# A change to a kernel

A Trainium2 kernel in raw Bass. Each change is traced through the code before it is run; then its result is given, and at the end why.

## The inputs

From the reference program:

~~~python
kernel_name = 'mk_gps_d1_gnn_r8_58dd70'
~~~

The reference program's inputs, by name, type and shape:

~~~text
x: float32 [1250, 1024]
src: int32 [40000]
dst: int32 [40000]
edge_weight: float32 [40000]
L0_gnn_W: float32 [1024, 1024]
L0_gnn_b: float32 [1024]
L0_mix_W_qkv: float32 [1024, 3072]
L0_mix_b_qkv: float32 [3072]
L0_mix_W_proj: float32 [1024, 1024]
L0_mix_b_proj: float32 [1024]
L0_ffn_router_weight: float32 [8, 1024]
L0_ffn_ff_pre_act_weight: float32 [8, 512, 1024]
L0_ffn_gate_weight: float32 [8, 512, 1024]
L0_ffn_ff_post_act_weight: float32 [8, 1024, 512]
~~~

## The kernel

This version passes the check below. Parts that the changes do not touch are left out, as marked.

~~~python
from contextlib import ExitStack, contextmanager
import concourse.bass as bass
from concourse import mybir
F32 = mybir.dt.float32
FR = mybir.dt.float32r
BF16 = mybir.dt.bfloat16
I32 = mybir.dt.int32
ALU = mybir.AluOpType
ACT = mybir.ActivationFunctionType
X = mybir.AxisListType.X
T = 1250
TT = 125
NT = T // TT
D = 1024
HC = D // 128
SC = 512
NG = 8
HG = 2
PAIRS = 4
KVW = 129
AW = 130
QCUT = [0, 418, 834, 1250]
UNITS = 2 * NT + 3 * PAIRS
NE = 40000
EC = NE // TT
BC = 8
EB = BC * TT
NBLK = EC // BC
BPG = NBLK // HG
NB = NT * NT
CHUNK = 128
CG = 4
NCH = -(-((NE + NB * (CHUNK - 1)) // CHUNK) // 8) * 8
NGR = NCH // CG
GT0 = 3
GL = (NGR - 2) // (2 * NT - GT0) // 2
BW = 129
MAGIC = 1.5 * 2.0**23
NX = 8
DFF = 512
FC = DFF // 128
CAP = 391
CAPR = CAP + 1
CA = CAPR // 4
EPS = 1.1920929e-07
LNEPS = 1e-05
class Count:
    def __init__(self, engine, sem):
        self.engine, self.sem, self.n = engine, sem, 0
    def then(self, instruction):
        instruction.then_inc(self.sem, 1)
        self.n = self.n + 1
        self.engine.wait_ge(self.sem, self.n)
    @contextmanager
    def loop(self, it, times, per):
        start = self.n
        self.n = start + it * per
        self.used = 0
        before = self.n
        inner = Body(self, before, per)
        yield inner
        assert inner.k == per, f"the body raises its semaphore {inner.k} times"
        self.n = start + times * per
class Body:
    def __init__(self, count, base, per):
        self.count, self.base, self.k = count, base, 0
    def then(self, instruction):
        instruction.then_inc(self.count.sem, 1)
        self.k += 1
        self.count.engine.wait_ge(self.count.sem, self.base + self.k)
def build(nc, x, edges_n, edges_c, w_c, wmain, bqkv, bg, wr_t, wpre, wgate, wpost, out, debug=None):
    with ExitStack() as ctx:
        names = [0]
        def at(off, shape, dt, name):
            t = nc.alloc_sbuf_tensor_at(name, shape, dt, offset=BASE + off)
            size = 4 if dt != BF16 else 2
            for n in shape[1:]:
                size *= n
            assert BASE + off + size <= nc.sbuf_usable_end, (name, BASE + off + size - nc.sbuf_usable_end)
            return t
        def sem(name):
            return ctx.enter_context(nc.semaphore(name))
        def dram(name, shape, dt=F32):
            return nc.dram_tensor(name, shape, dt).ap()
        BASE = -(-nc.sbuf_base // 32) * 32
        A = 0
        SL = A + 81920
        RAW = SL + 32768
        WR = RAW + 16384
        RR = WR + NB * BW * 4 + 16
        RR = -(-RR // 32) * 32
        xt_hi = at(A, [128, HC, T], FR, "xt_hi")
        xt_lo = at(A + 40000, [128, HC, T], FR, "xt_lo")
        s0_hi = at(SL, [128, 8, SC], FR, "s0_hi")
        s0_lo = at(SL + 16384, [128, 8, SC], FR, "s0_lo")
        raw = at(RAW, [128, 8, SC], F32, "raw")
# ... lines 97 to 127 left out
        def take(nbytes):
            nonlocal o
            r = o
            o += -(-nbytes // 32) * 32
            return r
# ... lines 133 to 152 left out
        CST = o
# ... lines 154 to 156 left out
        RECO = o
        rec = at(take(EC * 16), [TT, EC, 4], F32, "rec")
        PKO = o
# ... lines 160 to 163 left out
        EBO = o
# ... lines 165 to 167 left out
        ohs = at(CST + 10752, [128, 2, CG, 128], F32, "ohs")
        assert NCH * 16 <= 6656 and CST + 14848 <= PKO
        mvt = at(EBO, [128, 2, CG, 128], F32, "mvt")
        y_hi = at(A, [TT, NT, D], FR, "y_hi")
# ... lines 172 to 183 left out
        MW = TT * NT * (NT + 1) // 2
# ... lines 185 to 206 left out
        P = ctx.enter_context(nc.psum_tensor("P", [128, 8, 512], F32))
# ... lines 208 to 261 left out
        ohd_ok = sem("ohd_ok")
        ohs_ok = sem("ohs_ok")
        mv_ok = sem("mv_ok")
        adj_sum = sem("adj_sum")
# ... lines 266 to 318 left out
        MOE = 8 * NG
# ... lines 320 to 333 left out
        def _(sp):
            def load_group(g, first=False):
                for p in range(4):
                    if not first:
                        sp.wait_ge(lo_ok, g * 8 + 2 * p - 6)
                    sp.dma_start(raw[:, 2 * p:2 * p + 2, :], wm_v[:, g, 2 * p:2 * p + 2, :]).then_inc(raw_in[p], 16)
            for c in range(2):
                sp.dma_start(xin[:, c, :], x_v[:, c, :]).then_inc(x_in[c], 16)
            load_group(0, first=True)
            with sp.Fori(1, NT // 2) as it:
                for c in range(2):
                    sp.wait_ge(tr_done, it * 2 + c - 1)
                    sp.dma_start(xin[:, c, :], x_v[:, it * 2 + c, :]).then_inc(x_in[c], 16)
            with sp.Fori(0, HG) as cg:
                for k in range(1, 4):
                    load_group(cg * 3 + k)
# ... lines 350 to 353 left out
            for g in range(2):
                with sp.Fori(0, NT // 2) as it:
                    for c in range(2):
                        sp.wait_ge(g_evac, it * 2 + (g * NT + c + 1))
# ... lines 358 to 367 left out
            for c in range(2):
                sp.dma_start(xt2[:, c, :], x_v[:, c, :]).then_inc(res_in[c], 16)
                sp.dma_start(at2[:, c, :], att_v[:, c, :]).then_inc(res_in[c], 16)
            with sp.Fori(0, NT // 2 - 1) as it:
                for c in range(2):
                    sp.wait_ge(x2_ok, it * 2 + c + 1)
# ... lines 374 to 389 left out
            def load_moe(e, k, src):
                for p in range(4):
                    sp.wait_ge(lo_ok, e * 24 + (MOE + 8 * k + 2 * p - 6))
                    sp.dma_start(raw[:, 2 * p:2 * p + 2, :], src[:, 2 * p:2 * p + 2, :]).then_inc(raw_in[p], 16)
# ... lines 394 to 398 left out
            load_moe(0, 2, wpost[:, 0, :, :])
            with sp.Fori(0, NX - 1) as e:
                load_moe(e + 1, 0, wpre[:, e + 1, :, :])
                sp.wait_ge(etr, e * 8 + 8)
# ... lines 403 to 424 left out
        def _(act):
# ... lines 426 to 429 left out
            act.dma_start(bkt_d.rearrange("(p c) -> p c", p=TT), bkt[:, :]).then_inc(bkt_st, 16)
            def split_hi(g, dst, first=False, src=None):
                for s in range(8):
                    act.wait_ge(raw_in[s // 2], g * 16 + 16)
                    if not first:
                        act.wait_ge(w_used, g * 8 + (s - 7))
                    act.copy(dst[:, s, :], raw[:, s, :]).then_inc(hi_ok, 1)
            split_hi(0, s0_hi, first=True)
            with act.Fori(0, NT // 2) as it:
                for c in range(2):
                    act.wait_ge(var_ok, it * 2 + (c + 1))
                    act.activation(rstd[:, 0:1], rstd[:, 1:2], ACT.Sqrt).then_inc(std_ok, 1)
                    act.wait_ge(tr_done, it * 2 + (c + 1))
                    act.copy(xt_hi[:, :, bass.ds(it * 250 + c * TT, TT)].rearrange("p (b h) t -> p b h t", b=2),
                             P[:, 2 * c:2 * c + 2, 0:500].rearrange("p b (h t) -> p b h t", h=4)).then_inc(hi_x, 1)
            act.wait_ge(gstep, 2)
            act.dma_start(hist_d.rearrange("(a b) -> a b", a=NT), hist10[:, :]).then_inc(hist_st, 16)
            act.wait_ge(hist_st, 16)
            act.dma_start(hist[:, :], hist_d.rearrange("(p o) -> p o", o=1)).then_inc(hist_in, 16)
            act.wait_ge(bkt_st, 16)
            act.wait_ge(gstep, 6)
            def load_rows(cg, b):
                act.wait_ge(br_free, cg * BPG + (b + 1))
                act.dma_start(br[:, b % 2, :],
                              bkt_d[bass.ds(cg * (BPG * EB) + b * EB, EB)].partition_broadcast(NB)).then_inc(br_in[b % 2], 16)
            with act.Fori(0, HG) as cg:
                act.wait_ge(bias_free, cg + 1)
                for k in range(2):
                    act.dma_start(bkv[:, k, :], bqkv[bass.ds(cg * SC + (k + 1) * D, SC)].partition_broadcast(TT)).then_inc(bias_in, 16)
                act.dma_start(bq[:, :], bqkv[bass.ds(cg * SC, SC)].rearrange("(j p) -> p j", p=128),
                              allow_slow_non_contiguous=True).then_inc(bias_in, 16)
                for i in range(NT):
                    act.wait_ge(kv_evac, cg * 20 + (i + 1))
                    if i >= 2:
                        act.wait_ge(phik_ok, cg * NT + (i - 1))
                    act.activation(e_b[0:TT, i % 2, :], t_b[0:TT, i % 2, :], ACT.Exp).then_inc(act_step, 1)
                    act.activation(t_b[0:TT, i % 2, :], t_b[0:TT, i % 2, :], ACT.Relu).then_inc(er, 1)
                    if i == NT - 2:
                        split_hi(cg * 3 + 1, s0_hi)
                load_rows(cg, 0)
                for i in range(NT):
                    if i >= 2:
                        load_rows(cg, i - 1)
                    if i == NT - 2:
                        split_hi(cg * 3 + 2, s0_hi)
                act.wait_ge(phik_ok, cg * NT + NT)
                act.wait_ge(bias_in, cg * 48 + 48)
                for q in range(3 * PAIRS):
                    j, n = q // 3, QCUT[q % 3 + 1] - QCUT[q % 3]
                    if q == 3 * PAIRS - 1:
                        split_hi(cg * 3 + 3, s0_hi)
                    act.wait_ge(proj, cg * UNITS + (2 * NT + q + 1))
                    if q >= 2:
                        act.wait_ge(phiq_ok, cg * 12 + (q - 1))
                    act.activation(e_b[:, q % 2, 0:n], P[:, q % 4, 0:n], ACT.Exp, bias=bq[:, j:j + 1]).then_inc(act_step, 1)
                    act.activation(t_b[:, q % 2, 0:n], P[:, q % 4, 0:n], ACT.Relu, bias=bq[:, j:j + 1]).then_inc(q_evac, 1)
                    if q + 9 < BPG:
                        load_rows(cg, q + 9)
            def weighted(p, n):
                for c in range(CG):
                    if c % 2 == 0:
                        act.wait_ge(ohd_ok, n * 2 + (1 + c // 2))
                        act.copy(mvt[:, p, c:c + 2, TT:TT + 2], rl[:, bass.ds(n * CG + c, 2), 2:4]).then_inc(act_step, 1)
                    act.activation(mvt[:, p, c, 0:TT], ohd[:, p, c, 0:TT], ACT.Copy,
                                   scale=rl[:, bass.ds(n * CG + c, 1), 2]).then_inc(mv_ok, 1)
            act.wait_ge(phiq_ok, 24)
            for n in range(2 * NT):
                act.wait_ge(proj, HG * UNITS + n + 1)
                if n >= 2:
                    act.wait_ge(y_st[n % 2], 16 * (n // 2))
                act.copy(t_b[0:TT, n % 2, :], P[0:TT, n % 4, :]).then_inc(g_evac, 1)
                if n == GT0 - 1:
                    for p in range(2):
                        weighted(p, p)
                if n >= GT0:
                    with act.Fori(0, GL) as it:
                        for p in range(2):
                            weighted(p, it * 2 + (2 * GL * (n - GT0) + 2 + p))
                if n == NT - 2:
                    split_hi(7, s0_hi)
            zv = ein_d.rearrange("(p r) (h n) -> p (r h) n", p=128 - 16, h=2)
            act.dma_start(zv, zero[0:112, None, :].broadcast_to([112, NX * CAPR // 112 * 2, SC])).then_inc(ein_zero, 16)
            act.wait_ge(nrm_ok, 1)
            act.activation(nrm[:, :, :], nrm[:, :, :], ACT.Sqrt).then_inc(nrm_sq, 1)
            act.wait_ge(nsc_ok, 1)
            act.wait_ge(w_used, 8 * NG)
            for j in range(NT):
                act.wait_ge(y_in[j % 4], 16 * (j // 4 + 1))
                act.activation(y_hi[:, j, :], yraw[:, j % 4, :], ACT.Copy, scale=nsc[:, 0, j:j + 1]).then_inc(yh_ok, 1)
            def adj_hi(i, h):
                act.copy(w_hi[:, 5 * h:5 * h + 5, :],
                         adj[:, bass.ds(i * (NT * BW) + h * (5 * BW), 5 * BW)].rearrange("p (j c) -> p j c", c=BW)[:, :, 0:TT]).then_inc(wh_ok, 1)
            for h in range(2):
                adj_hi(0, h)
            with act.Fori(0, NT) as i:
                act.wait_ge(var2, i + 1)
                act.activation(rstd[:, 0:1], rstd[:, 1:2], ACT.Sqrt).then_inc(std2, 1)
            with act.Fori(0, NT // 2) as it:
                for c in range(2):
                    act.wait_ge(tr2, it * 2 + (c + 1))
                    act.copy(h2t[:, c, :, :].rearrange("p (b h) t -> p b (h t)", b=2), P[:, 2 * c:2 * c + 2, 0:500]).then_inc(h2t_ok, 1)
            act.wait_ge(dmax_ok, 1)
            act.activation(small["pr"][:, :, :], small["pr"][:, :, :], ACT.Exp).then_inc(exp_ok, 1)
            with act.Fori(0, NT // 2) as it:
                for c in range(2):
                    act.wait_ge(vb_mm, it * 2 + (c + 1))
                    act.copy(vb[:, :, bass.ds(it * 250 + c * TT, TT)].rearrange("p (b e) t -> p b e t", b=2),
                             P[0:TT, 2 * c:2 * c + 2, 0:500].rearrange("p b (e t) -> p b e t", e=4)).then_inc(vb_ok, 1)
            def split_moe(e, k, dst):
                for s in range(8):
                    act.wait_ge(raw_in[s // 2], e * 48 + 16 * (NG + k + 1))
                    if k == 0:
                        act.wait_ge(w_used, e * 24 + (MOE - 24 + s + 1 + 0))
                    else:
                        act.wait_ge(w_used, e * 24 + (MOE - 24 + 8 * k + s + 1))
                    act.copy(dst[:, s, :], raw[:, s, :]).then_inc(hi_ok, 1)
            def ex_split_hi(e1):
                for h in range(HC):
                    act.wait_ge(etr, e1 * 8 + (h + 1))
                    act.copy(ex_hi[:, h, :], P[:, h % 2, 0:CAPR]).then_inc(exh, 1)
            act.wait_ge(lg_evac, NT)
            act.wait_ge(vb_mm, NT)
            split_moe(0, 0, s0_hi)
            act.wait_ge(ein_st, 16 * 2 * NT)
            act.wait_ge(cs_mm, NX)
            split_moe(0, 1, s1_hi)
            split_moe(0, 2, s2_hi)
            ex_split_hi(0)
            def swiglu(e):
                for m in range(FC):
                    act.wait_ge(pg_mm, e * FC + (m + 1))
                    if m >= 2:
                        act.wait_ge(gf_ok, e * FC + (m - 1))
                    act.activation(sg[:, m % 2, :], P[:, 4 + m % 2, 0:CAPR], ACT.Silu).then_inc(sg_ok, 1)
                    act.wait_ge(gf_ok, e * FC + (m + 1))
                    act.copy(g_hi[:, m, :], gf[:, m % 2, :]).then_inc(gh_ok, 1)
            def results(e):
                for u in range(0, 8, 2):
                    act.wait_ge(dn_mm, e * 8 + (u + 1))
                    act.wait_ge(eo_st[u % 4], e * 32 + 16 * (u // 4))
                    act.copy(eo[:, u % 4, :], P[0:CA, 6 + u % 2, :]).then_inc(eo_ok, 1)
            with act.Fori(0, NX - 1) as e:
                swiglu(e)
                split_moe(e + 1, 0, s0_hi)
                split_moe(e + 1, 1, s1_hi)
                ex_split_hi(e + 1)
# ... lines 576 to 579 left out
        def _(pool):
# ... lines 581 to 607 left out
            for c in range(2):
                pool.wait_ge(scat[c], 16)
            with pool.Fori(0, NBLK // 2) as it:
                for c in range(2):
                    pool.wait_ge(rs_ok, it * 2 + (c + 1))
# ... lines 613 to 620 left out
            pool.dma_start(rl[:, :, :], rec_d.rearrange("(p k) f -> p k f", p=128)).then_inc(rl_in, 16)
            with pool.Fori(0, NT // 2) as it:
                for c in range(2):
                    pool.wait_ge(res_in[c], it * 32 + 32)
# ... lines 625 to 651 left out
        def _(dve):
            v = nc.vector
            steps = Count(dve, dve_step)
            def floor_div(dst, src, by, add=0.0):
                steps.then(v.tensor_scalar(dst, src, 1.0 / by, add / by - 0.498, ALU.mult, ALU.add))
                steps.then(v.tensor_scalar(dst, dst, MAGIC, MAGIC, ALU.add, ALU.subtract))
# ... lines 658 to 672 left out
            def split_lo(g, hi, lo):
                for s in range(8):
                    dve.wait_ge(hi_ok, g * 8 + (s + 1))
                    v.tensor_tensor(lo[:, s, :], raw[:, s, :], hi[:, s, :].bitcast(F32), ALU.subtract).then_inc(lo_ok, 1)
            def normalize(st, src, dst, var, std, n):
                for h in range(2):
                    ins = v.bn_stats(stats[:, h, :], src[:, h * SC:(h + 1) * SC])
                st.then(ins)
                v.memset(rstd[:, 0:1], 0.0)
                st.then(v.bn_aggr(mv[:, :], stats[:, :, :]))
                v.tensor_scalar(rstd[:, 1:2], mv[:, 1:2], LNEPS, None, ALU.add).then_inc(var, 1)
                dve.wait_ge(std, n)
                st.then(v.reciprocal(rstd[:, 0:1], rstd[:, 0:1]))
                return v.tensor_scalar(dst, src, mv[:, 0:1], rstd[:, 0:1], ALU.subtract, ALU.mult)
            with dve.Fori(0, NT // 2) as it, steps.loop(it, NT // 2, 6) as st:
                for c in range(2):
                    dve.wait_ge(x_in[c], it * 16 + 16)
# ... lines 690 to 692 left out
                    v.tensor_tensor(xt_lo[:, :, sl].rearrange("p (b h) t -> p b h t", b=2),
                                    P[:, 2 * c:2 * c + 2, 0:500].rearrange("p b (h t) -> p b h t", h=4),
                                    xt_hi[:, :, sl].bitcast(F32).rearrange("p (b h) t -> p b h t", b=2),
                                    ALU.subtract).then_inc(lo_x, 1)
            split_lo(0, s0_hi, s0_lo)
            dve.wait_ge(graph_mm, 1)
            steps.then(v.tensor_tensor(hq[:, :, :], P[0:80, 7, 0:80].rearrange("p (a b) -> p a b", a=8), mask80[:, :, :], ALU.mult))
# ... lines 700 to 718 left out
            def places(cg, b, st):
                dve.wait_ge(br_in[b % 2], cg * (8 * BPG) + 16 * (b // 2 + 1))
                v.tensor_scalar(oht[:, :], br[:, b % 2, :], iotap[0:NB, 0:1], None, ALU.is_equal).then_inc(br_free, 1)
                dve.wait_ge(br_free, cg * BPG + (b + 3))
                dve.wait_ge(graph_mm, cg * BPG + (GM0 + b))
                st.then(v.tensor_tensor_scan(sm[:, :], oht[:, :], oht[:, :], carry[:, 0:1], ALU.add, ALU.max))
                st.then(v.tensor_copy(carry[:, :], sm[:, EB - 1:EB]))
                v.scalar_tensor_tensor(out=sm[:, :], in0=sm[:, :], scalar=base1[:, 0:1], in1=oht[:, :],
                                       op0=ALU.add, op1=ALU.mult).then_inc(sm_ok, 1)
            def records(cg, b, st):
                c = b % 2
                dve.wait_ge(graph_mm, cg * BPG + (GM0 + b + 1))
                pos = P[0:TT, 7, 256:256 + BC]
                st.then(v.tensor_scalar(pk[:, 0, :], pos, 1.0 / CHUNK, -0.498, ALU.mult, ALU.add))
                st.then(v.tensor_scalar(pk[:, 0, :], pk[:, 0, :], MAGIC, MAGIC, ALU.add, ALU.subtract))
                st.then(v.scalar_tensor_tensor(out=pk[:, 1, :], in0=pk[:, 0, :], scalar=-float(CHUNK), in1=pos,
                                               op0=ALU.mult, op1=ALU.add))
                dve.wait_ge(scat[c], cg * (8 * BPG * BC) + (16 + 16 * BC * (b // 2)))
                st.then(v.scalar_tensor_tensor(out=idx[:, c, :], in0=pk[:, 1, :], scalar=float(NCH), in1=pk[:, 0, :],
                                               op0=ALU.mult, op1=ALU.add))
                v.tensor_copy(rs[:, c, :, :], rec[:, bass.ds(cg * (BPG * BC) + b * BC, BC), :]).then_inc(rs_ok, 1)
            def attention(cg, j, st):
                for gg in range(5):
# ... lines 742 to 746 left out
                    st.then(v.reciprocal(z, z))
                    if gg == 0 and j >= 2:
                        dve.wait_ge(sa_st[j % 2], cg * 32 + 16)
                    for t in range(2):
# ... lines 751 to 753 left out
                    ins.then_inc(at_evac, 1)
            with dve.Fori(0, HG) as cg, steps.loop(cg, HG, 2 * BPG + 4 * BPG + 2 * 20) as st:
                dve.wait_ge(bias_in, cg * 48 + 48)
                for i in range(NT):
# ... lines 758 to 765 left out
                    if i == NT - 2:
                        split_lo(cg * 3 + 1, s0_hi, s0_lo)
                for i in range(NT):
                    dve.wait_ge(proj, cg * UNITS + (NT + i + 1))
# ... lines 770 to 772 left out
                                    bkv[:, 1, :].rearrange("p (j c) -> p j c", j=PAIRS), ALU.add).then_inc(kv_evac, 1)
                    if i == 0:
                        dve.wait_ge(er, cg * NT + NT)
                        v.scalar_tensor_tensor(out=phik[:, NT - 1, :], in0=e_b[0:TT, (NT - 1) % 2, :], scalar=1.0,
                                               in1=t_b[0:TT, (NT - 1) % 2, :], op0=ALU.min, op1=ALU.add).then_inc(phik_ok, 1)
                    if i >= 2:
                        if i >= 3:
                            records(cg, i - 3, st)
                        places(cg, i - 2, st)
                    if i == NT - 2:
                        split_lo(cg * 3 + 2, s0_hi, s0_lo)
                dve.wait_ge(kv_mm, cg * NT + NT)
                for h in range(2):
                    for a in range(2):
                        r = slice(64 * a, 64 * a + 64)
                        src = P[r, 4 + h, 0:2 * KVW].rearrange("p (j c) -> p j c", j=2)
                        v.tensor_copy(kvblk[r, 2 * h:2 * h + 2, 64 * a:64 * a + 64], src[:, :, 64 * a:64 * a + 64]).then_inc(kvblk_ok, 1)
                        v.tensor_copy(kvblk[r, 2 * h:2 * h + 2, 128 + a:129 + a], src[:, :, 128:129]).then_inc(kvblk_ok, 1)
                for q in range(3 * PAIRS):
                    j, a = q // 3, QCUT[q % 3]
                    n = QCUT[q % 3 + 1] - a
                    if q == 3 * PAIRS - 1:
                        split_lo(cg * 3 + 3, s0_hi, s0_lo)
                    dve.wait_ge(q_evac, cg * 12 + (q + 1))
                    if q % 3 == 0 and j >= 2:
                        dve.wait_ge(at_mm, cg * 20 + 5 * (j - 1))
                    ins = v.scalar_tensor_tensor(out=phiq[:, j % 2, a:a + n], in0=e_b[:, q % 2, 0:n], scalar=1.0,
                                                 in1=t_b[:, q % 2, 0:n], op0=ALU.min, op1=ALU.add)
                    ins.then_inc(phiq_ok, 1)
                    records(cg, q + 7, st)
                    places(cg, q + 8, st)
                    if q % 3 == 0 and j >= 1:
                        attention(cg, j - 1, st)
                records(cg, BPG - 1, st)
                attention(cg, PAIRS - 1, st)
                for c in range(2):
                    dve.wait_ge(sa_st[c], cg * 32 + 32)
                v.memset(mv[:, :], 0.0).then_inc(bias_free, 1)
            step = NB * BW // 4
            for k in range(4):
                v.memset(adj[:, k * step:(k + 1) * step], 0.0)
            v.memset(rstd[:, 0:1], 0.0).then_inc(adj_sum, 2 * CG)
            dve.wait_ge(rl_in, 16)
            def one_hots(p, n, k):
                a, oh, done = ((1, ohd, ohd_ok), (0, ohs, ohs_ok))[k // 2]
                h = k % 2
                v.tensor_tensor(oh[:, p, 2 * h:2 * h + 2, 0:TT], iota[:, None, :].broadcast_to([128, 2, TT]),
                                rl[:, bass.ds(n * CG + 2 * h, 2), a:a + 1].broadcast_to([128, 2, TT]), ALU.is_equal).then_inc(done, 1)
            def offsets(n):
                return nc.values_load_multi_w_load_instructions(offs[0:1, bass.ds(n * CG, 2 * CG)], engines=[dve.engine],
                                                                min_val=0, max_val=(NB - 1) * BW)[1]
            def add_blocks(p, n, at_, more=True):
                dve.wait_ge(ch_mm, n + 1)
                for c in range(CG):
                    blk = adj[:, bass.ds(at_[CG * p + c], BW)]
                    dve.wait_ge(adj_sum, n * CG + (2 * CG + c))
                    v.tensor_tensor(blk, blk, P[0:TT, 4 + 2 * p + c // 2, (c % 2) * BW:(c % 2 + 1) * BW], ALU.add).then_inc(adj_sum, 1)
                    if more:
                        one_hots(p, n + 2, c)
            for p in range(2):
                for k in range(4):
                    one_hots(p, p, k)
            for k in range(2 * NT - GT0):
                if k + GT0 == NT - 1:
                    split_lo(7, s0_hi, s0_lo)
                with dve.Fori(0, GL) as it:
                    at_ = offsets(it * 2 + 2 * GL * k)
                    for p in range(2):
                        add_blocks(p, it * 2 + (2 * GL * k + p), at_)
            at_ = offsets(NGR - 2)
            for p in range(2):
                add_blocks(p, NGR - 2 + p, at_, more=False)
            dve.wait_ge(adj_sum, NCH + 2 * CG)
            a4 = adj[:, :].rearrange("p (d s c) -> p d s c", d=NT, s=NT)
            v.tensor_reduce(nrm[:, 0, :], a4[:, :, :, TT].rearrange("p d s -> p s d"), X, ALU.add)
            v.tensor_reduce(nrm[:, 1, :], a4[:, :, :, TT + 1].rearrange("p d s -> p s d"), X, ALU.add)
            v.tensor_reduce(nrm[:, 2, :], a4[:, :, :, TT + 2], X, ALU.add)
            steps.then(v.tensor_reduce(nrm[:, 3, :], a4[:, :, :, TT + 3], X, ALU.add))
            for k in range(4):
                ins = v.tensor_scalar(nrm[:, k, :], nrm[:, k, :], 1.0 if k % 2 else 1e-30, None, ALU.max)
            ins.then_inc(nrm_ok, 1)
            dve.wait_ge(nrm_sq, 1)
            for k in range(2):
                steps.then(v.tensor_tensor(nsc[:, k, :], nrm[:, 2 * k, :], nrm[:, 2 * k + 1, :], ALU.mult))
            v.reciprocal(nsc[:, :, :], nsc[:, :, :]).then_inc(nsc_ok, 1)
            dve.wait_ge(nsc_ok, 1)
            for j in range(NT):
                dve.wait_ge(yh_ok, j + 1)
                v.scalar_tensor_tensor(out=y_lo[:, j, :], in0=yraw[:, j % 4, :], scalar=nsc[:, 0, j:j + 1],
                                       in1=y_hi[:, j, :].bitcast(F32), op0=ALU.mult, op1=ALU.subtract).then_inc(yl_ok, 1)
            def adj_lo(i, h, k):
                dve.wait_ge(wh_ok, k)
                v.tensor_tensor(w_lo[:, 5 * h:5 * h + 5, :],
                                adj[:, bass.ds(i * (NT * BW) + h * (5 * BW), 5 * BW)].rearrange("p (j c) -> p j c", c=BW)[:, :, 0:TT],
                                w_hi[:, 5 * h:5 * h + 5, :].bitcast(F32), ALU.subtract).then_inc(wl_ok, 1)
            for h in range(2):
                adj_lo(0, h, h + 1)
            def adj_hi_dve(i, h, k):
                dve.wait_ge(wh_free, k)
                v.tensor_copy(w_hi[:, 5 * h:5 * h + 5, :],
                              adj[:, bass.ds(i * (NT * BW) + h * (5 * BW), 5 * BW)].rearrange("p (j c) -> p j c", c=BW)[:, :, 0:TT]).then_inc(wh_ok, 1)
            dve.wait_ge(bg_in, 16)
            def residual(i, c, n_res, st):
                dve.wait_ge(agg_mm, n_res)
                st.then(v.scalar_tensor_tensor(out=gt2[:, c, :], in0=P[0:TT, 2 * c:2 * c + 2, :].rearrange("p b n -> p (b n)"),
                                               scalar=nsc[:, 1, bass.ds(i, 1)], in1=bgb[:, :], op0=ALU.mult, op1=ALU.add))
                dve.wait_ge(res_ok, n_res)
                v.scalar_tensor_tensor(out=xt2[:, c, :], in0=gt2[:, c, :], scalar=0.0, in1=xt2[:, c, :],
                                       op0=ALU.max, op1=ALU.add).then_inc(x2_ok, 1)
                dve.wait_ge(x2_ok, n_res)
                normalize(st, xt2[:, c, :], at2[:, c, :], var2, std2, n_res).then_inc(h2_ok, 1)
            with dve.Fori(0, NT // 2 - 1) as it, steps.loop(it, NT // 2 - 1, 8) as st:
                for c in range(2):
                    for h in range(2):
                        adj_hi_dve(it * 2 + (c + 1), h, it * 4 + (2 * c + h + 1))
                        adj_lo(it * 2 + (c + 1), h, it * 4 + (2 * c + h + 3))
                    residual(it * 2 + c, c, it * 2 + (c + 1), st)
            for h in range(2):
                adj_hi_dve(NT - 1, h, 2 * (NT - 2) + h + 1)
                adj_lo(NT - 1, h, 2 * (NT - 1) + h + 1)
            for c in range(2):
                residual(NT - 2 + c, c, NT - 1 + c, steps)
            s = small
            with dve.Fori(0, NT // 2) as it:
                for c in range(2):
                    dve.wait_ge(lg_mm, it * 2 + (c + 1))
                    v.tensor_copy(s["lg"][:, bass.ds(it * 2 + c, 1), :], P[0:TT, 4 + c, None, 0:NX]).then_inc(lg_evac, 1)
            dve.wait_ge(lg_evac, NT)
            def per_token(a):
                return a[:, :, None].broadcast_to([TT, NT, NX])
            def per_expert(a):
                return a[:, None, :].broadcast_to([TT, NT, NX])
# ... lines 905 to 927 left out
            for w, oh in (("wk1", "ohe1"), ("wk2", "ohe2")):
                steps.then(v.tensor_tensor(s["cand"][:, :, :], s[oh][:, :, :], per_token(s[w]), ALU.mult))
                steps.then(v.tensor_tensor(s["v"][:, :, :], s["v"][:, :, :], s["cand"][:, :, :], ALU.add))
            with dve.Fori(0, NT // 2) as it:
                for c in range(2):
                    for h in range(2):
# ... lines 934 to 939 left out
            dve.wait_ge(vb_ok, NT)
            with dve.Fori(0, NX // 2) as it:
                for c in range(2):
                    e = it * 2 + c
# ... lines 944 to 983 left out
            def ex_split_lo(e1):
                for h in range(HC):
                    dve.wait_ge(exh, e1 * 8 + (h + 1))
                    v.tensor_tensor(ex_lo[:, h, :], P[:, h % 2, 0:CAPR], ex_hi[:, h, :].bitcast(F32), ALU.subtract).then_inc(exl, 1)
            def moe_lo(e, k, hi, lo):
                for q in range(8):
                    dve.wait_ge(hi_ok, e * 24 + (MOE + 8 * k + q + 1))
                    v.tensor_tensor(lo[:, q, :], raw[:, q, :], hi[:, q, :].bitcast(F32), ALU.subtract).then_inc(lo_ok, 1)
            def swiglu(e, st):
                for m in range(FC):
                    dve.wait_ge(sg_ok, e * FC + (m + 1))
                    v.tensor_tensor(gf[:, m % 2, :], sg[:, m % 2, :], P[:, 2 + m % 2, 0:CAPR], ALU.mult).then_inc(gf_ok, 1)
                    dve.wait_ge(gh_ok, e * FC + (m + 1))
                    v.tensor_tensor(g_lo[:, m, :], gf[:, m % 2, :], g_hi[:, m, :].bitcast(F32), ALU.subtract).then_inc(gl_ok, 1)
            def results(e):
                for u in range(8):
                    dve.wait_ge(dn_mm, e * 8 + (u + 1))
                    if u >= 4:
                        dve.wait_ge(eo_st[u % 4], e * 32 + 16)
                    v.tensor_copy(eo[:, u % 4, :], P[0:CA, 6 + u % 2, :]).then_inc(eo_ok, 1)
                for c in range(4):
                    dve.wait_ge(eo_st[c], e * 32 + 32)
            moe_lo(0, 0, s0_hi, s0_lo)
            dve.wait_ge(ein_st, 16 * 2 * NT)
            dve.wait_ge(cs_mm, NX)
            moe_lo(0, 1, s1_hi, s1_lo)
            moe_lo(0, 2, s2_hi, s2_lo)
            ex_split_lo(0)
            with dve.Fori(0, NX - 1) as e:
                swiglu(e, None)
                moe_lo(e + 1, 0, s0_hi, s0_lo)
                moe_lo(e + 1, 1, s1_hi, s1_lo)
                ex_split_lo(e + 1)
                results(e)
                moe_lo(e + 1, 2, s2_hi, s2_lo)
            swiglu(NX - 1, None)
            results(NX - 1)
            for i in range(NT):
                c = i % 2
                dve.wait_ge(g1_in[c], 32 * (i // 2 + 1))
                dve.wait_ge(x2_in[c], 16 * (i // 2 + 1))
                steps.then(v.scalar_tensor_tensor(out=x2t[:, c, :], in0=r1t[:, c, :], scalar=s["wk1"][:, i:i + 1], in1=x2t[:, c, :],
                                                  op0=ALU.mult, op1=ALU.add))
                v.scalar_tensor_tensor(out=x2t[:, c, :], in0=r2t[:, c, :], scalar=s["wk2"][:, i:i + 1], in1=x2t[:, c, :],
                                       op0=ALU.mult, op1=ALU.add).then_inc(o_ok, 1)
        @block.tensor
        def _(pe):
            mm = nc.tensor.matmul
            def three(out, lh, ll, rh, rl_, first, last):
                mm(out, lh, rh, start=first, stop=False)
                mm(out, lh, rl_, start=False, stop=False)
                return mm(out, ll, rh, start=False, stop=last)
            pe.wait_ge(const_ok, 9)
            with pe.Fori(0, NT // 2) as it:
                for c in range(2):
                    pe.wait_ge(xn_ok, it * 2 + (c + 1))
                    for h in range(HC):
                        ins = nc.tensor.transpose(P[:, 2 * c + h // 4, (h % 4) * TT:(h % 4 + 1) * TT],
                                                  xin[:, c, h * 128:(h + 1) * 128], ident[0:TT, 0:TT])
                    ins.then_inc(tr_done, 1)
                    pe.wait_ge(lo_x, it * 2 + (c + 1))
            pe.wait_ge(ohb_ok, 2)
            for k in range(EC // 8):
                ins = mm(P[0:80, 7, 0:80], oh_d[:, 8 * k:8 * k + 8, :].rearrange("p a b -> p (a b)"),
                         oh_s[:, 8 * k:8 * k + 8, :].rearrange("p a b -> p (a b)"), start=(k == 0), stop=(k == EC // 8 - 1))
            ins.then_inc(graph_mm, 1)
            pe.wait_ge(gstep, 1)
            mm(P[0:NT, 7, 128:128 + NT], sel80[:, :], hs[:, :], start=True, stop=True).then_inc(graph_mm, 1)
            pe.wait_ge(gstep, 3)
            mm(P[0:NB, 7, 160:161], upper[:, :], nch[:, 0:1], start=True, stop=True).then_inc(graph_mm, 1)
            pe.wait_ge(gstep, 4)
            mm(P[0:1, 6, 0:NCH], ones[0:NB, 0:1], ge[:, :], start=True, stop=True).then_inc(graph_mm, 1)
            pe.wait_ge(gstep, 6)
            def positions(cg, b):
                pe.wait_ge(sm_ok, cg * BPG + (b + 1))
                for c in range(BC):
                    ins = mm(P[0:TT, 7, 256 + c:257 + c], sm[:, c * TT:(c + 1) * TT], ones[0:NB, 0:1], start=True, stop=True)
                ins.then_inc(graph_mm, 1)
            def row_tile(out, i, g, first, last):
                for s in range(8):
                    if first:
                        pe.wait_ge(lo_ok, g * 8 + (s + 1))
                    ins = three(out, xt_hi[:, s, i * TT:(i + 1) * TT], xt_lo[:, s, i * TT:(i + 1) * TT],
                                s0_hi[:, s, :], s0_lo[:, s, :], s == 0, s == 7)
                    if last and s < 7:
                        ins.then_inc(w_used, 1)
                return ins
            def kv_tile(cg, i):
                pe.wait_ge(kv_evac, cg * 20 + (NT + i + 1))
                pe.wait_ge(phik_ok, cg * NT + (i + 1))
                if i == 0:
                    pe.wait_ge(at_evac, cg * 20 + 1)
                for j in range(PAIRS):
                    ins = mm(P[:, 4 + j // 2, (j % 2) * KVW:(j % 2 + 1) * KVW], phik[:, i, j * 128:(j + 1) * 128],
                             vt[:, i % 2, j, :], start=(i == 0 and j % 2 == 0), stop=(i == NT - 1), skip_group_check=True)
                ins.then_inc(kv_mm, 1)
            def attend(cg, j):
                pe.wait_ge(phiq_ok, cg * 12 + 3 * (j + 1))
                if j == 0:
                    pe.wait_ge(kvblk_ok, cg * 8 + 8)
                for gg in range(5):
                    u = 5 * j + gg
                    if u >= 2:
                        pe.wait_ge(at_evac, cg * 20 + u)
                    for t in range(2):
                        i = 2 * gg + t
                        ins = mm(P[0:TT, 4 + u % 2, t * AW:(t + 1) * AW], phiq[:, j % 2, i * TT:(i + 1) * TT],
                                 kvblk[:, j, :], start=True, stop=True)
                    ins.then_inc(at_mm, 1)
            with pe.Fori(0, HG) as cg:
                for i in range(NT):
                    if i >= 4:
                        pe.wait_ge(kv_evac, cg * 20 + (i - 3))
                    ins = row_tile(P[0:TT, i % 4, :], i, cg * 3, i == 0, i == NT - 1)
                    ins.then_inc(proj, 1)
                    if i == NT - 1:
                        pe.wait_ge(proj, cg * UNITS + (i + 1))
                        pe.nop().then_inc(w_used, 1)
                for i in range(NT):
                    pe.wait_ge(kv_evac, cg * 20 + (NT + i - 3))
                    ins = row_tile(P[0:TT, (NT + i) % 4, :], i, cg * 3 + 1, i == 0, i == NT - 1)
                    ins.then_inc(proj, 1)
                    if i == NT - 1:
                        pe.wait_ge(proj, cg * UNITS + (NT + i + 1))
                        pe.nop().then_inc(w_used, 1)
                    if i >= 1:
                        kv_tile(cg, i - 1)
                    if i >= 3:
                        positions(cg, i - 3)
                kv_tile(cg, NT - 1)
                for q in range(3 * PAIRS):
                    j, a = q // 3, QCUT[q % 3]
                    n = QCUT[q % 3 + 1] - a
                    if q < 4:
                        pe.wait_ge(kv_evac, cg * 20 + (2 * NT - 3 + q))
                    else:
                        pe.wait_ge(q_evac, cg * 12 + (q - 3))
                    for s in range(8):
                        if q == 0:
                            pe.wait_ge(lo_ok, cg * 24 + (16 + s + 1))
                        ins = three(P[:, q % 4, 0:n], s0_hi[:, s, j * 128:(j + 1) * 128], s0_lo[:, s, j * 128:(j + 1) * 128],
                                    xt_hi[:, s, a:a + n], xt_lo[:, s, a:a + n], s == 0, s == 7)
                        if q == 3 * PAIRS - 1 and s < 7:
                            ins.then_inc(w_used, 1)
                    ins.then_inc(proj, 1)
                    if q == 3 * PAIRS - 1:
                        pe.wait_ge(proj, cg * UNITS + UNITS)
                        pe.nop().then_inc(w_used, 1)
                    positions(cg, q + 7)
                    if q % 3 == 0 and j >= 1:
                        attend(cg, j - 1)
                positions(cg, BPG - 1)
                attend(cg, PAIRS - 1)
            def chunk_group(p, n):
                pe.wait_ge(ohs_ok, n * 2 + 2)
                pe.wait_ge(adj_sum, n * CG + CG)
                for c in range(CG):
                    pe.wait_ge(mv_ok, n * CG + (c + 1))
                    b, a = 4 + 2 * p + c // 2, (c % 2) * BW
                    mm(P[0:TT, b, a:a + TT + 2], ohs[:, p, c, 0:TT], mvt[:, p, c, 0:TT + 2], start=True, stop=True)
                    ins = mm(P[0:TT, b, a + TT + 2:a + BW], ohd[:, p, c, 0:TT], mvt[:, p, c, TT:TT + 2], start=True, stop=True)
                ins.then_inc(ch_mm, 1)
            for n in range(2 * NT):
                g, i = n // NT, n % NT
                if n >= 4:
                    pe.wait_ge(g_evac, n - 3)
                ins = row_tile(P[0:TT, n % 4, :], i, 6 + g, i == 0, i == NT - 1)
                ins.then_inc(proj, 1)
                if i == NT - 1:
                    pe.wait_ge(proj, HG * UNITS + n + 1)
                    pe.nop().then_inc(w_used, 1)
                if n >= GT0:
                    with pe.Fori(0, GL) as it:
                        for p in range(2):
                            chunk_group(p, it * 2 + (2 * GL * (n - GT0) + p))
            for p in range(2):
                chunk_group(p, NGR - 2 + p)
            def aggregate(c, it, h0):
                for j in range(NT):
                    pe.wait_ge(yl_ok, j + 1)
                    if j % 5 == 0:
                        pe.wait_ge(wl_ok, it * 4 + (2 * c + j // 5 + 1))
                    for h in range(2):
                        ins = three(P[0:TT, 2 * c + h, :], w_hi[:, j, :], w_lo[:, j, :], y_hi[:, j, h * SC:(h + 1) * SC],
                                    y_lo[:, j, h * SC:(h + 1) * SC], j == 0, j == NT - 1)
                    if j == 4:
                        ins.then_inc(wh_free, 1)
                ins.then_inc(agg_mm, 1)
            pe.wait_ge(g_evac, 2 * NT)
            with pe.Fori(0, NT // 2) as it:
                for c in range(2):
                    if c == 0:
                        pass
                    aggregate(c, it, 0)
                    pe.wait_ge(agg_mm, it * 2 + (c + 1))
                    pe.nop().then_inc(wh_free, 1)
                    pe.wait_ge(x2_ok, it * 2 + c) if False else None
            pe.wait_ge(x2_ok, NT)
            pe.wait_ge(h2_in, 16)
            pe.wait_ge(wr_in, 16)
            for i in range(NT):
                c = i % 2
                for h in range(HC):
                    ins = nc.tensor.transpose(P[:, 2 * c + h // 4, (h % 4) * TT:(h % 4 + 1) * TT],
                                              h2a[:, i, h * 128:(h + 1) * 128], ident[0:TT, 0:TT])
                ins.then_inc(tr2, 1)
                pe.wait_ge(h2t_ok, i + 1)
                for h in range(HC):
                    ins = mm(P[0:TT, 4 + c, 0:NX], h2t[:, c, h, :], wrt[:, h, :], start=(h == 0), stop=(h == HC - 1))
                ins.then_inc(lg_mm, 1)
                pe.wait_ge(lg_evac, i + 1)
            with pe.Fori(0, NT // 2) as it:
                for c in range(2):
                    pe.wait_ge(diag_ok, it * 2 + (c + 1))
                    for h in range(2):
                        ins = mm(P[0:TT, 2 * c + h, 0:500], ones[0:TT, 0:TT], diag[:, c, 4 * h:4 * h + 4, :].rearrange("p a b -> p (a b)"),
                                 start=True, stop=True)
                    ins.then_inc(vb_mm, 1)
                    pe.wait_ge(vb_ok, it * 2 + (c + 1))
            with pe.Fori(0, NX // 2) as it:
                for c in range(2):
                    at_ = 0
                    for i in range(NT):
                        pe.wait_ge(cmp_ok, it * 20 + (c * NT + i + 1))
                        for j in range(i + 1):
                            ins = mm(P[0:TT, 6, bass.ds(it * 2 + (c + j * NX), 1)], cmpm[:, c, at_ + j * TT:at_ + (j + 1) * TT],
                                     onesb[0:TT, 0:1], start=(i == 0), stop=(i == NT - 1), skip_group_check=True)
                        at_ += (i + 1) * TT
                    ins.then_inc(cs_mm, 1)
            def transposes(e1):
                pe.wait_ge(rows_in, e1 * 16 + 16)
                for h in range(HC):
                    if h >= 2:
                        pe.wait_ge(exl, e1 * 8 + (h - 1))
                    for a in range(4):
                        ins = nc.tensor.transpose(P[:, h % 2, a * CA:(a + 1) * CA], rows[:, a, h * 128:(h + 1) * 128], ident[0:CA, 0:CA])
                    ins.then_inc(etr, 1)
            def up(e):
                for m in range(FC):
                    ms = slice(m * 128, (m + 1) * 128)
                    if m >= 2:
                        pe.wait_ge(gf_ok, e * FC + (m - 1))
                    for k, (hi, lo) in enumerate(((s0_hi, s0_lo), (s1_hi, s1_lo))):
                        for h in range(HC):
                            if m == 0:
# ... lines 1229 to 1231 left out
                            ins = three(P[:, 2 + 2 * k + m % 2, 0:CAPR], hi[:, h, ms], lo[:, h, ms], ex_hi[:, h, :], ex_lo[:, h, :],
                                        h == 0, h == HC - 1)
                            if m == FC - 1 and not (k == 1 and h == HC - 1):
                                ins.then_inc(w_used, 1)
                    ins.then_inc(pg_mm, 1)
# ... lines 1237 to 1253 left out
            transposes(0)
            with pe.Fori(0, NX - 1) as e:
                up(e)
                transposes(e + 1)
# ... lines 1258 to 1260 left out
def kernel(x, src, dst, edge_weight, L0_gnn_W, L0_gnn_b, L0_mix_W_qkv, L0_mix_b_qkv, L0_mix_W_proj, L0_mix_b_proj,
# ... lines 1262 to 1287 left out
    args = [nc.dram_tensor(k, a.shape, mybir.dt.from_np(a.dtype), kind="ExternalInput").ap() for k, a in arrays.items()]
    out = nc.dram_tensor("out", [T, D], F32, kind="ExternalOutput").ap()
# ... lines 1290 to 1293 left out
~~~

## The check

Each version is built for the chip and then run in the instruction-level simulator with its race detector on. The run must end, and the outputs must be finite and agree with the reference within bounds. A version can fail by a data race, a semaphore race, a deadlock, NaN or inf, wrong values, a read of memory that it has not written, or a refusal by the build. The simulator fills memory that was never written with NaN and refuses most reads of bytes that still belong to an earlier tile.

## Change 1, to the kernel above

~~~diff
--- before.py
+++ after.py
@@ -1059,7 +1059,7 @@
                 for c in range(BC):
                     ins = mm(P[0:TT, 7, 256 + c:257 + c], sm[:, c * TT:(c + 1) * TT], ones[0:NB, 0:1], start=True, stop=True)
                 ins.then_inc(graph_mm, 1)
-            def row_tile(out, i, g, first, last):
+            def row_tile(out, i, g, first, last, between=None):
                 for s in range(8):
                     if first:
                         pe.wait_ge(lo_ok, g * 8 + (s + 1))
@@ -1067,6 +1067,8 @@
                                 s0_hi[:, s, :], s0_lo[:, s, :], s == 0, s == 7)
                     if last and s < 7:
                         ins.then_inc(w_used, 1)
+                    if between:
+                        between(s)
                 return ins
             def kv_tile(cg, i):
                 pe.wait_ge(kv_evac, cg * 20 + (NT + i + 1))
@@ -1135,9 +1137,9 @@
                 positions(cg, BPG - 1)
                 attend(cg, PAIRS - 1)
             def chunk_group(p, n):
-                pe.wait_ge(ohs_ok, n * 2 + 2)
                 pe.wait_ge(adj_sum, n * CG + CG)
                 for c in range(CG):
+                    pe.wait_ge(ohs_ok, n * 2 + (1 + c // 2))
                     pe.wait_ge(mv_ok, n * CG + (c + 1))
                     b, a = 4 + 2 * p + c // 2, (c % 2) * BW
                     mm(P[0:TT, b, a:a + TT + 2], ohs[:, p, c, 0:TT], mvt[:, p, c, 0:TT + 2], start=True, stop=True)
@@ -1147,15 +1149,15 @@
                 g, i = n // NT, n % NT
                 if n >= 4:
                     pe.wait_ge(g_evac, n - 3)
-                ins = row_tile(P[0:TT, n % 4, :], i, 6 + g, i == 0, i == NT - 1)
+                def between(s, n=n):
+                    if n >= GT0 and 1 <= s <= 2 * GL:
+                        k = 2 * GL * (n - GT0) + s - 1
+                        chunk_group(k % 2, k)
+                ins = row_tile(P[0:TT, n % 4, :], i, 6 + g, i == 0, i == NT - 1, between)
                 ins.then_inc(proj, 1)
                 if i == NT - 1:
                     pe.wait_ge(proj, HG * UNITS + n + 1)
                     pe.nop().then_inc(w_used, 1)
-                if n >= GT0:
-                    with pe.Fori(0, GL) as it:
-                        for p in range(2):
-                            chunk_group(p, it * 2 + (2 * GL * (n - GT0) + p))
             for p in range(2):
                 chunk_group(p, NGR - 2 + p)
             def aggregate(c, it, h0):
~~~

### Trace

1. The diff, hunk by hunk.
   - `row_tile` gains `between=None`, and after each `s` it calls `between(s)`. This touches only the PE stream, inside an open accumulation group in bank `n % 4`.
   - `chunk_group` drops the single wait `ohs_ok >= n*2+2` and waits per `c` for `n * 2 + (1 + c // 2)`. Buffers are `ohs`, `mvt`, `ohd`; banks 4 to 7.
   - The `for n in range(2 * NT)` loop defines `between`. The `pe.Fori(0, GL)` block that ran chunk groups after `proj` is removed, so chunk groups now run inside the row tile, before its `proj` increment.

2. Constants. NT = 10. NCH: (40000 + 100*127)//128 = 411, rounded up to a multiple of 8 gives 416. NGR = 104. GT0 = 3, GL = 102//17//2 = 3, so 2*GL = 6. UNITS = 20 + 12 = 32, and HG*UNITS = 64.

3. Are all groups still covered, each once? `k = 2 * GL * (n - GT0) + s - 1` for `1 <= s <= 6`. n = 3 gives k = 0..5, n = 10 gives 42..47, n = 19 gives 96..101. The trailing loop takes 102 and 103. Slot `k % 2` equals the former `p`, since 6*(n-3) is even. Coverage and slots agree with the DVE order `it * 2 + (2 * GL * k + p)`. The default `n=n` of `between` binds correctly.

4. Does the changed `ohs_ok` wait still cover the bytes? `one_hots` with k = 2 writes `ohs[:, p, 0:2]` and with k = 3 writes `ohs[:, p, 2:4]`, each raising `ohs_ok` by one on completion. Group n therefore has 2n+1 after its first half and 2n+2 after its second. The matmul for c = 0, 1 needs the first half and waits 2n+1; c = 2, 3 waits 2n+2. VectorE is strict FIFO per the Trainium skill's PSUM page, and these are increments on the producing instructions. `ohd` is reached through `mv_ok`, because `weighted` waits `ohd_ok >= n * 2 + (1 + c // 2)` before raising it. Closed.

5. Does interleaving chunk matmuls with `start=True` disturb the open group of the row tile? The Trainium skill's PSUM page says that a first matmul clears written-bits only in its own 2 KiB bank and quadrants. The row tile is in `P[0:TT, n % 4, :]`, banks 0 to 3; chunk groups write `4 + 2 * p + c // 2`, banks 4 to 7. They are disjoint, so the row's partial sum survives.

6. Are banks 4 to 7 free when group 0 starts in row 3? Group 0 waits `adj_sum >= 4`, first met by `v.memset(rstd[:, 0:1], 0.0).then_inc(adj_sum, 2 * CG)`, which is behind the attention and records reads in the VectorE stream. Group 1 waits 8, met by the same instruction. Group 2 waits 12, met by the four additions of group 0. Starting earlier than before on PE does not weaken these waits.

7. Now the producer of `mvt`. PE in group n waits `mv_ok >= n * CG + (c + 1)`. The only printed increments are in `weighted` on ScalarE. Its schedule in `for n in range(2 * NT)`:
   - every trip opens with `act.wait_ge(proj, HG * UNITS + n + 1)`;
   - at n = 2, `if n == GT0 - 1`, it does `weighted(0, 0)` and `weighted(1, 1)`, taking `mv_ok` to 8;
   - at n = 3 it does `it * 2 + (2 * GL * (n - GT0) + 2 + p)`, groups 2..7, only after `proj >= 68`.

   Question: can group 2 be weighted before row 3 of PE ends?

8. `proj` by count. The two `cg` trips give 32 each: 64. Rows n = 0, 1, 2 give 65, 66, 67. The 68th increment is `ins.then_inc(proj, 1)` after `row_tile` returns for n = 3. In the old order that increment preceded all chunk groups of row 3, so ScalarE could run groups 2..7 while PE worked through 0..5.

9. Run PE at n = 3 in the new order. `n >= 4` is false, so there is no evacuation wait.
   - s = 0: three matmuls, `between` does nothing.
   - s = 1: k = 0; `mv_ok` needs 1..4. Available after ScalarE trip 2, whose `proj` wait of 67 is already met by row 2.
   - s = 2: k = 1; needs 5..8. Available.
   - s = 3: k = 2; `adj_sum >= 12` comes from group 0's additions after `ch_mm >= 1`; `ohs_ok >= 5` comes from `one_hots(0, 2, 2)` in that same VectorE step. Then `pe.wait_ge(mv_ok, 2 * 4 + 1)`, that is 9.

   `mv_ok` stands at 8. The ninth increment is in ScalarE trip 3, behind `proj >= 68`. The 68th `proj` increment lies behind s = 3..7 of this same row on the PE stream.

10. Is there another route out? All printed `proj` increments are on PE instructions in program order, and `weighted` for group 2 appears only at ScalarE trip 3. The queue's reordering does not help: the Trainium skill's TensorE page says only LDWEIGHTS is pulled ahead and matmuls stay in program order, and a semaphore wait in the stream stands in front of the increment in any case. VectorE does what it can for groups 0 and 1, then waits on `ch_mm >= 3`. The cycle is closed: PE waits for ScalarE, ScalarE waits for PE.

11. A middle row as a cross-check. At n = 10, PE needs groups 42..47 before `proj` reaches 75. ScalarE trip 9 has reached groups 38..43, so 42 and 43 would be ready and 44 would not. The mismatch is structural: ScalarE leads by two groups, the row now demands six.

12. Remaining places. The `w_used` increments for `s < 7` stay on row-tile matmuls, since `ins` inside `row_tile` is not overwritten by `between`. The returned `ins` is still the s = 7 matmul. Offsets are plain integers, so operands stay legal. Nothing here fails sooner.

13. Weighing. Slots, banks, one-hot waits and coverage hold. The one fault is the cycle `mv_ok >= 9` against `proj >= 68` in row 3, which arises on every schedule and before any output is produced. No race is seen ahead of it. The forecast is a deadlock.

Verdict before the run: it deadlocks (chance of passing: 2 in 100).

### Result

The version deadlocked.

~~~text
DeadlockException: Deadlock detected!
simulate(): machine quiescent with 15 timeline(s) still parked — deadlock:
  Core 0: ACT waits for PE, PE waits for ACT.
  The program has branches, so an instruction said to be still to come may never run.
  Core 0: ACT is stuck at I-1309 (EventSemaphore, just before kernel.py:500): proj (Sem129) is 67 and must be >= 68. PE I-12355 (Matmult, kernel.py:1035) would add 1, but comes 58 instructions after I-12279, where PE is stuck; 16 more instructions would add to it.
  Core 0: PE is stuck at I-12279 (Matmult, kernel.py:1145): mv_ok (Sem155) is 8 and must be >= 9. ACT I-1336 (Activation, kernel.py:493) would add 1, but comes 7 instructions after I-1309, where ACT is stuck; 135 more instructions would add to it.
  Core 0: PL is stuck at I-3946 (TensorTensor, kernel.py:625): res_in0 (Sem173) is 0 and must be >= 32. SP I-440 (DMACopy, kernel.py:369) would add 16, but comes 27 instructions after I-16007, where SP is stuck; 3 more instructions would add to it.
  Core 0: DVE is stuck at I-5735 (RegisterAlu, just before kernel.py:829): ch_mm (Sem157) is 2 and must be >= 3. PE I-12292 (Matmult, kernel.py:1146) would add 1, but comes 10
~~~

## Trying a fix

Step 9 found it: `mv_ok` is 8 of 9, `proj` 67 of 68. `weighted` must run one row earlier on ScalarE. The same slip then threatens row 9: `split_lo(7)` precedes additions 36 to 41, yet its `hi_ok` needs that row's last `w_used`. It moves behind them.

~~~diff
--- before.py
+++ after.py
@@ -502,8 +502,8 @@
                     for p in range(2):
                         weighted(p, p)
-                if n >= GT0:
+                if GT0 - 1 <= n < 2 * NT - 1:
                     with act.Fori(0, GL) as it:
                         for p in range(2):
-                            weighted(p, it * 2 + (2 * GL * (n - GT0) + 2 + p))
+                            weighted(p, it * 2 + (2 * GL * (n - GT0 + 1) + 2 + p))
                 if n == NT - 2:
                     split_hi(7, s0_hi)
@@ -834,5 +834,5 @@
                     one_hots(p, p, k)
             for k in range(2 * NT - GT0):
-                if k + GT0 == NT - 1:
+                if k + GT0 == NT:
                     split_lo(7, s0_hi, s0_lo)
                 with dve.Fori(0, GL) as it:
~~~

Trip 2 weights groups 0 to 7 and trip 18 ends at 103, so each is weighted once. Group 43, in trip 8, needs only chunk group 41 of row 9; `split_hi(7)` follows it, and `split_lo(7)` now stands before row 10's additions. Slot reuse stays guarded by `ch_mm` and `ohd_ok`. The risk left is an order in the left-out SyncE lines, or a detector complaint about matmuls amid an open group; both look small. Chance of passing: 88 in 100.

The patched version passed the check.

The run confirms the patch as a whole; it was not run on a chip. It cures the cycle: the groups that a row takes no longer wait for that row's `proj`. No run tested the `split_lo` hunk alone. Given up is order: `split_lo(7)` follows additions 36 to 41, and from row 3 on each row's evacuation follows six more weighted groups than before. By count, PE could instead take the groups one row later, with eight trailing; untried.

## Why change 1 failed

The deciding rule comes from the code: each stream runs its waits in order, so a wait must not need an increment that stands behind it. Before the change, the row's `proj` increment preceded its chunk groups, and ScalarE could weight them. By count, the same rule forbids `split_lo(7)` ahead of additions that row 9 now needs. A chip would hang too; the Trainium skill's page on hangs names unsatisfiable semaphore waits as a cause.

The trace in hindsight. The forecast was right, and by the real cause. Steps 7 to 9 decided it and hold; the recounted constants and group ranges agree. Step 10's prediction that VectorE stops at `ch_mm >= 3` is printed in the message, and so are the values of step 9. Step 11's middle row was not reached in the failing run. The trace did not look at `split_hi(7, s0_hi)` and `split_lo(7, s0_hi, s0_lo)`. No step that decides rests on left-out lines.

To carry over. When consumer work is moved ahead of a stream's own increment, count how far the producer can run before it waits on that increment, and compare it with the units the consumer now takes first: here two groups ready against six demanded.
